# A change to a kernel

A Trainium2 kernel in raw Bass. Each change is traced through the code before it is run; then its result is given, and at the end why.

## The inputs

From the reference program:

~~~python
kernel_name = 'mk_recurrent_d1_jaxref_r4_81f34e'
~~~

The reference program's inputs, by name, type and shape:

~~~text
L0_attn_x: float32 [16, 512, 256]
L0_attn_conv_dw_w: float32 [256, 1, 3]
L0_attn_conv_dw_b: float32 [256]
L0_attn_conv_pw_w: float32 [256, 256]
L0_attn_conv_pw_b: float32 [256]
L0_attn_conv_norm_g: float32 [256]
L0_attn_gru_norm_g: float32 [256]
L0_attn_gru_w: float32 [512, 256]
L0_attn_ff_norm_g: float32 [256]
L0_attn_ff_w1: float32 [1024, 256]
L0_attn_ff_b1: float32 [1024]
L0_attn_ff_w2: float32 [256, 1024]
L0_attn_ff_b2: float32 [256]
L0_ffn_w_gate: float32 [704, 256]
L0_ffn_w_up: float32 [704, 256]
L0_ffn_w_down: float32 [256, 704]
~~~

## The kernel

This version passes the check below. Parts that the changes do not touch are left out, as marked.

~~~python
import concourse.bass as bass
from concourse import mybir
from contextlib import ExitStack
F32 = mybir.dt.float32
F32R = mybir.dt.float32r
BF16 = mybir.dt.bfloat16
I16 = mybir.dt.uint16
ALU = mybir.AluOpType
ACT = mybir.ActivationFunctionType
AX = mybir.AxisListType
P = 128
LN_EPS = 1e-5
NORM_FLOOR_SQ = 1e-24
FP4_BLOCK = 16
FP4_MAX = 6.0
SCALE_FLOOR = 1e-12
UNIT = 2.0 ** -63
HALF_CODE = 32
CODE_MASK = 0xFFC0
NUDGE = 1.0 + 2.0 ** -22
class Steps:
    def __init__(self, sem):
        self.sem, self.base, self.n = sem, 0, 0
    def start(self, base):
        self.base, self.n = base, 0
    def mark(self, instruction):
        self.n += 1
        instruction.then_inc(self.sem, 1)
        return self.base + self.n
def mixed_recurrent_kernel(nc, x, columns, pw_t, gru_t, w1_t, w2_t, w_gate, w_up, w_down, identity, out):
    B, L, D = x.shape
    T = L // P
    KD = D // P
    NF = w1_t.shape[1]
    KF = NF // P
    NI = w_gate.shape[0]
    HALF = NI // 2
    KI = -(-NI // P)
    LAST = NI - (KI - 1) * P
    NBD, NBI = D // FP4_BLOCK, NI // FP4_BLOCK
    NFULL = NI // P
    WT = 2 * NFULL + 1
    assert B % 2 == 0 and 2 * LAST == P and KD == 2 and T == 4
    ctx = ExitStack()
    with ctx:
        def sb(name, shape, dt=F32):
            return ctx.enter_context(nc.sbuf_tensor(name, shape, dt))
        def ps(name, shape, dt=F32):
            return ctx.enter_context(nc.psum_tensor(name, shape, dt))
        def sem(name):
            return ctx.enter_context(nc.semaphore(name))
# ... lines 52 to 82 left out
        xq_hi = sb("xq_hi", [P, KD, L], F32R)
        xq_lo = sb("xq_lo", [P, KD, L], F32R)
# ... lines 85 to 98 left out
        sl = sb("sl", [P, 2, HALF])
        hid = sb("hid", [P, T, NI])
# ... lines 101 to 116 left out
        gu_rows = hid[:].rearrange("p t n -> p (t n)")[:, 0:WT * D].rearrange("p (t d) -> p t d", d=D)
        gu_ps = ps("gu_ps", [P, 2, 2, 512])
        w_ps = ps("w_ps", [P, 4, 512])
        ld_x = sem("x_loaded")
# ... lines 121 to 154 left out
        bc_done = sem("bc_done")
        xs_ready = sem("xs_ready")
        xshi_ready = sem("xshi_ready")
        xslo_ready = sem("xslo_ready")
        gate_done = sem("gate_done")
        hidden_done = sem("hidden_done")
        coef_ready = sem("coef_ready")
# ... lines 162 to 166 left out
        gelu_ready = sem("gelu_ready")
        ff2_done = sem("ff2_done")
        sg_ready = sem("sg_ready")
        out_ready = sem("out_ready")
        last_ready = sem("last_ready")
        stored = sem("stored")
        gu_done = sem("gu_done")
        silu_ready = sem("silu_ready")
        hid_ready = sem("hid_ready")
        hq_ready = sem("hq_ready")
        hqt_done = sem("hqt_done")
        hqthi_ready = sem("hqthi_ready")
        hqtlo_ready = sem("hqtlo_ready")
        dn_done = sem("dn_done")
        g_ready = sem("g_ready")
        dve_step = sem("dve_step")
        pool_step = sem("pool_step")
        x_v = x.rearrange("b (t p) d -> b p t d", p=P)
        out_v = out.rearrange("b (t p) d -> b p t d", p=P)
        block = ctx.enter_context(nc.Block())
        scaled_weights = ((ld_gru, gru_f, gru_hi, gru_lo), (ld_w1, w1_f, w1_hi, w1_lo))
        def ff1_bank(j):
            return gu_ps[:, 1 - j // 2 % 2, j % 2, :]
        hqt_ps = (w_ps[:, 2:4, :].rearrange("p b n -> p (b n)")[:, 0:KI * P]
                  .rearrange("p (k n) -> p k n", n=P))
        def weight_places(p, dst):
            bank = w_ps[:, 2 + p % 2, :].rearrange("p (k t n) -> p k t n", k=KD, t=2)
            places = []
            for t in range(min(2, WT - 2 * p)):
                r = 2 * p + t
                if r < 2 * NFULL:
                    at = r // NFULL * NI + r % NFULL * P
                    places.append((dst[:, :, at:at + P], bank[:, :, t, :]))
                else:
                    for u in range(2):
                        at = u * NI + NFULL * P
                        places.append((dst[:, :, at:at + LAST], bank[:, :, t, u * LAST:(u + 1) * LAST]))
            return places
        def over_chunks(engine, body):
            body(0, 0, False, True)
            with engine.Fori(0, (B - 2) // 2) as i:
                body(i * 2 + 1, 1, True, True)
                body(i * 2 + 2, 0, True, True)
            return body(B - 1, 1, True, False)
        @block.sync
        def _(sp):
# ... lines 213 to 222 left out
            def load(c):
                sp.wait_ge(xn_ready, c)
                sp.dma_start(x_in[:], x_v[c]).then_inc(ld_x, 16)
            def store(c):
                sp.wait_ge(out_ready, c + 1)
                sp.dma_start(out_v[c], o[:]).then_inc(stored, 16)
# ... lines 229 to 240 left out
        def _(pool):
# ... lines 242 to 246 left out
            def layernorm_scales(c, base):
                steps.start(base)
                pool.wait_ge(stats_ready, c + 1)
                TT = nc.gpsimd.tensor_tensor
                TT(rstd[:], ln_in[:], neg_half[:], ALU.pow).then_inc(rstd_ready, 1)
                pool.wait_ge(rstd_ready, c + 1)
                n = steps.mark(TT(rms_t[:, 1, :], rms_t[:, 0, :], rstd[:], ALU.mult))
                pool.wait_ge(pool_step, n)
                n = steps.mark(TT(rms_t[:, 2, :], rms_t[:, 1, :], rstd[:], ALU.mult))
                pool.wait_ge(pool_step, n)
                TT(rms0[:], rms_t[:, 2, :], neg_half[:], ALU.pow).then_inc(rms0_ready, 1)
            def rms_scale(n):
                pool.wait_ge(ss_ready, n + 1)
                nc.gpsimd.tensor_tensor(inv_rms[:], ss_row[:], neg_half[:], ALU.pow).then_inc(inv_ready, 1)
            def output_sum(c, parity):
                pool.wait_ge(sg_ready, T * (c + 1))
                pool.wait_ge(xres_ready, 16 * (c + 1))
                nc.gpsimd.tensor_tensor(o[:], o[:], x_res[:, parity], ALU.add).then_inc(out_ready, 1)
            layernorm_scales(0, 1)
            for j, (_, src, hi, lo) in enumerate(scaled_weights):
                for k in range(KD):
                    pool.wait_ge(whi_ready, KD * j + k + 1)
                    nc.gpsimd.tensor_tensor(lo[:, k, :], src[:, k, :], hi[:, k, :].bitcast(F32),
                                            ALU.subtract).then_inc(wlo_ready, 1)
            def body(c, parity, tail, front):
                rms_scale(c * 2)
                if front:
                    layernorm_scales(c + 1, 1 + (c + 1) * 2)
                rms_scale(c * 2 + 1)
                if tail:
                    output_sum(c - 1, 1 - parity)
            over_chunks(pool, body)
        @block.vector
        def _(dve):
            V = nc.vector
            steps = Steps(dve_step)
            def blocks(ap, nb):
                return ap.rearrange("p (b k) -> p b k", k=FP4_BLOCK)
            def spread(ap, nb):
                return ap.unsqueeze(2).to_broadcast([P, nb, FP4_BLOCK])
            def fp4_scales(src, nb):
                am, scale, wide, inv = q_amax[:, 0:nb], q_scale[:, 0:nb], q_wide[:, 0:nb], q_inv[:, 0:nb]
                s = steps.mark(V.tensor_reduce(am, blocks(src, nb), AX.X, ALU.max, apply_absolute_value=True))
                dve.wait_ge(dve_step, s)
                s = steps.mark(V.tensor_scalar(wide, am, NUDGE / FP4_MAX / UNIT, SCALE_FLOOR * NUDGE / UNIT,
                                               ALU.mult, ALU.max))
                V.tensor_scalar(scale, am, 1.0 / FP4_MAX / UNIT, SCALE_FLOOR / UNIT, ALU.mult, ALU.max)
                dve.wait_ge(dve_step, s)
                return steps.mark(V.reciprocal(inv, wide))
            def fp4_ratios(src, nb, scales):
                dve.wait_ge(dve_step, scales)
                return steps.mark(V.scalar_tensor_tensor(blocks(q_y[:, 0:nb * FP4_BLOCK], nb), blocks(src, nb),
                                                         UNIT, spread(q_inv[:, 0:nb], nb), ALU.mult, ALU.mult))
            def fp4_round(nb, ratios):
                n = nb * FP4_BLOCK
                high_half = q_y[:, 0:n].bitcast(I16).rearrange("p (n h) -> p n h", h=2)[:, :, 1]
                dve.wait_ge(dve_step, ratios)
                s = steps.mark(V.tensor_scalar(q_e[:, 0:n], high_half, HALF_CODE, None, ALU.add))
                dve.wait_ge(dve_step, s)
                return steps.mark(V.tensor_scalar(q_m[:, 0:n], q_e[:, 0:n], CODE_MASK, None, ALU.bitwise_and))
            def fp4_values(dst, nb, rounded):
                dve.wait_ge(dve_step, rounded)
                return V.scalar_tensor_tensor(blocks(dst, nb), blocks(q_m[:, 0:nb * FP4_BLOCK].bitcast(BF16), nb),
                                              1.0 / UNIT, spread(q_scale[:, 0:nb], nb), ALU.mult, ALU.mult)
            def quantise(src, dst, nb):
                rounded = fp4_round(nb, fp4_ratios(src, nb, fp4_scales(src, nb)))
                return fp4_values(dst, nb, rounded)
            def front_moments(c):
                dve.wait_ge(ld_x, 16 * (c + 1))
                for t in range(T):
                    last = V.bn_stats(stats[:, t, :], x_in[:, t, :])
                s = steps.mark(last)
                dve.wait_ge(dve_step, s)
                V.memset(carrier[:], 0.0)
                for t in range(T):
                    last = V.bn_aggr(moments[:, t, :], stats[:, t, :])
                s = steps.mark(last)
                dve.wait_ge(dve_step, s)
                var = moments[:, :, 1]
                V.tensor_scalar(ln_in[:], var, 1.0, LN_EPS, ALU.mult, ALU.add)
                V.tensor_scalar(rms_t[:, 0, :], var, 1.0, NORM_FLOOR_SQ * LN_EPS / D, ALU.mult,
                                ALU.max).then_inc(stats_ready, 1)
            def front_rows(c):
                dve.wait_ge(rstd_ready, c + 1)
                dve.wait_ge(pw_done, KD * c)
                dve.wait_ge(xc_ready, c)
                for t in range(T):
                    last = V.tensor_scalar(xn[:, t, :], x_in[:, t, :], moments[:, t, 0:1],
                                           rstd[:, t:t + 1], ALU.subtract, ALU.mult)
                last.then_inc(xn_ready, 1)
                dve.wait_ge(xn_ready, c + 1)
            def front_fp4(c):
                dve.wait_ge(xqt_done, KD * c)
                flat = lambda a: a[:].rearrange("p t d -> p (t d)")
                quantise(flat(xn), flat(xq), T * NBD).then_inc(xq_ready, 1)
            def front_taps(c):
                for k in range(KD):
                    dve.wait_ge(y0_ready, KD * c + k + 1)
                    tap = lambda j: w_ps[:, k, 0:L - (2 - j)]
                    s = steps.mark(V.scalar_tensor_tensor(y[:, k, 1:L], tap(1), dww[:, k, 1:2], y[:, k, 1:L],
                                                          ALU.mult, ALU.add))
                    dve.wait_ge(dve_step, s)
                    V.scalar_tensor_tensor(y[:, k, 2:L], tap(0), dww[:, k, 0:1], y[:, k, 2:L],
                                           ALU.mult, ALU.add).then_inc(y_ready, 1)
            def front_fp4_low(c):
                for k in range(KD):
                    dve.wait_ge(xqhi_ready, KD * c + k + 1)
                    V.tensor_tensor(xq_lo[:, k, :], gu_ps[:, 1, k, :], xq_hi[:, k, :].bitcast(F32),
                                    ALU.subtract).then_inc(xqlo_ready, 1)
            def hidden(c, t, h):
                dve.wait_ge(silu_ready, 2 * T * c + 2 * t + h + 1)
                V.tensor_tensor(hid[:, t, h * HALF:(h + 1) * HALF], sl[:, h, :],
                                gu_ps[:, h, 1, 0:HALF], ALU.mult).then_inc(hid_ready, 1)
            def hidden_scales(c, t):
                dve.wait_ge(hid_ready, 2 * T * c + 2 * t + 2)
                return fp4_scales(hid[:, t, :], NBI)
            def hidden_values(c, t, rounded):
                dve.wait_ge(hqt_done, KD + T * c + t - 1)
                fp4_values(hq[:, t % 2, 0:NI], NBI, rounded).then_inc(hq_ready, 1)
            def hidden_low(c, t):
                dve.wait_ge(hqthi_ready, T * c + t + 1)
                dve.wait_ge(dn_done, T * c + t)
                V.tensor_tensor(hqt_lo[:], hqt_ps, hqt_hi[:].bitcast(F32), ALU.subtract).then_inc(hqtlo_ready, 1)
            def add_squares(n):
                dve.wait_ge(sq_ready, KD * (n + 1))
                V.tensor_tensor(sqs[:], sq[:, 0, :], sq[:, 1, :], ALU.add).then_inc(sqs_ready, 1)
            def clamp_sums(n, bank):
                dve.wait_ge(ss_done, n + 1)
                V.tensor_scalar(ss_row[:], bank[:, 0:T], 1.0 / D, NORM_FLOOR_SQ / D, ALU.mult,
                                ALU.max).then_inc(ss_ready, 1)
            def scaled(n, src, bank, ready):
                dve.wait_ge(bc_done, n + 1)
                dve.wait_ge(*ready)
                for k in range(KD):
                    V.tensor_tensor(xs[:, k, :], bank, src[:, k, :], ALU.mult).then_inc(xs_ready, 1)
            def scaled_low(n):
                for k in range(KD):
                    dve.wait_ge(xshi_ready, KD * n + k + 1)
                    V.tensor_tensor(xs_lo[:, k, :], xs[:, k, :], xs_hi[:, k, :].bitcast(F32),
                                    ALU.subtract).then_inc(xslo_ready, 1)
            def recurrence(c, k):
                dve.wait_ge(sigh_ready, KD * c + k + 1)
                V.scalar_tensor_tensor(cand[:, k, :], gu_ps[:, k, 1, :], 0.5, cand[:, k, :],
                                       ALU.add, ALU.max).then_inc(cand_ready, 1)
                dve.wait_ge(cand_ready, KD * c + k + 1)
                s = steps.mark(V.tensor_tensor(cand[:, k, :], cand[:, k, :], take[:, k, :], ALU.mult))
                dve.wait_ge(dve_step, s)
                s = steps.mark(V.tensor_tensor_scan(x2[:, k, :], keep[:, k, :], cand[:, k, :], 0.0,
                                                    ALU.mult, ALU.add))
                dve.wait_ge(dve_step, s)
                V.tensor_tensor(x2[:, k, :], x2[:, k, :], x1[:, k, :], ALU.add).then_inc(x2_ready, 1)
            def weight_low(p):
                dve.wait_ge(wqhi_ready, p + 1)
                for (lo, src), (hi, _) in zip(weight_places(p, gu_lo), weight_places(p, gu_hi)):
                    last = V.tensor_tensor(lo, src, hi.bitcast(F32), ALU.subtract)
                last.then_inc(wqlo_ready, 1)
            def output(c, t, bank):
                dve.wait_ge(ff2_done, T * c + t + 1)
                if t == 0:
                    dve.wait_ge(stored, 16 * c + 16)
                V.tensor_tensor(o[:, t, :], bank[:, 0:D], g[:, t, :], ALU.mult).then_inc(sg_ready, 1)
            V.memset(carrier[:], 0.0).then_inc(stored, 16)
            dve.wait_ge(ld_const, 32)
            s = steps.mark(V.tensor_scalar(gains[:], gains[:], 1.0, None, ALU.add))
            dve.wait_ge(dve_step, s)
            for k in range(KD):
                last = V.tensor_scalar(dww[:, k, :], dww[:, k, :], gains[:, 0, k:k + 1], None, ALU.mult)
            last.then_inc(small_ready, 1)
            dve.wait_ge(small_ready, 1)
# ... lines 416 to 432 left out
            def down_weight(e):
                dve.wait_ge(wqt_done, NFULL + e)
                quantise(dn_rows[:, e, :], hq[:, e, 0:NI], NBI).then_inc(wq_ready, 1)
            def down_weight_low(e):
                dve.wait_ge(dnhi_ready, e + 1)
                cut = slice(e * P, (e + 1) * P)
                V.tensor_tensor(dn_lo[:, :, cut], hqt_ps, dn_hi[:, :, cut].bitcast(F32),
                                ALU.subtract).then_inc(dnlo_ready, 1)
            prologue_steps = steps.n
            quant = 6
            chunk_steps = 4 * quant + 2 * KD + (2 + quant) + KD
            first_steps = chunk_steps - 2
            def body(c, parity, tail, front):
                steps.start(prologue_steps + first_steps + (c - 1) * chunk_steps if tail else prologue_steps)
                if tail:
                    hidden_values(c - 1, 1, fp4_round(NBI, steps.base))
                hidden(c, 0, 0)
                hidden(c, 0, 1)
                if tail:
                    scales = hidden_scales(c - 1, 2)
                hidden(c, 1, 0)
                add_squares(c * 2)
                if tail:
                    hidden_low(c - 1, 1)
                hidden(c, 1, 1)
                if tail:
                    ratios = fp4_ratios(hid[:, 2, :], NBI, scales)
                else:
                    down_weight(0)
                clamp_sums(c * 2, w_ps[:, 0, :])
                if tail:
                    rounded = fp4_round(NBI, ratios)
                hidden(c, 2, 0)
                if tail:
                    hidden_values(c - 1, 2, rounded)
                    scales = hidden_scales(c - 1, 3)
                hidden(c, 2, 1)
                if tail:
                    ratios = fp4_ratios(hid[:, 3, :], NBI, scales)
                    hidden_low(c - 1, 2)
                else:
                    down_weight_low(0)
                    down_weight(1)
                scaled(c * 2, x1, w_ps[:, 1, :], (x1_ready, KD * (c + 1)))
                if tail:
                    dve.wait_ge(dve_step, ratios)
                hidden(c, 3, 0)
                scaled_low(c * 2)
                if tail:
                    rounded = fp4_round(NBI, ratios)
                hidden(c, 3, 1)
                if tail:
                    hidden_values(c - 1, 3, rounded)
                else:
                    down_weight_low(1)
                if front:
                    front_moments(c + 1)
                recurrence(c, 0)
                if tail:
                    hidden_low(c - 1, 3)
                recurrence(c, 1)
                add_squares(c * 2 + 1)
                if tail:
                    output(c - 1, 0, w_ps[:, 0, :])
                clamp_sums(c * 2 + 1, gu_ps[:, 0, 0, :])
                if front:
                    front_rows(c + 1)
                scales = hidden_scales(c, 0)
                scaled(c * 2 + 1, x2, gu_ps[:, 0, 1, :], (x2_ready, KD * (c + 1)))
                scaled_low(c * 2 + 1)
                if tail:
                    output(c - 1, 1, w_ps[:, 1, :])
                ratios = fp4_ratios(hid[:, 0, :], NBI, scales)
                hidden_values(c, 0, fp4_round(NBI, ratios))
                if tail:
                    output(c - 1, 2, w_ps[:, 2, :])
                    output(c - 1, 3, w_ps[:, 3, :])
                if front:
                    front_fp4(c + 1)
                    front_taps(c + 1)
                ratios = fp4_ratios(hid[:, 1, :], NBI, hidden_scales(c, 1))
                hidden_low(c, 0)
                if front:
                    front_fp4_low(c + 1)
                    assert steps.n == (chunk_steps if tail else first_steps), steps.n
                return ratios
            ratios = over_chunks(dve, body)
            for t in range(1, T):
                if t > 1:
                    ratios = fp4_ratios(hid[:, t, :], NBI, hidden_scales(B - 1, t))
                hidden_values(B - 1, t, fp4_round(NBI, ratios))
                hidden_low(B - 1, t)
            for t in range(T):
                dve.wait_ge(g_ready, T * (B - 1) + t + 1)
                output(B - 1, t, gu_ps[:, t // 2, t % 2, :])
                dve.wait_ge(sg_ready, T * (B - 1) + t + 1)
                if t == 0:
# ... lines 530 to 532 left out
        def _(act):
            A = nc.scalar
# ... lines 535 to 537 left out
            act.dma_start(gru_f, gru_t.rearrange("(t p) n -> p t n", p=P)).then_inc(ld_gru, 16)
            def front_xc(c):
                act.wait_ge(xn_ready, c + 1)
                act.wait_ge(rms0_ready, c + 1)
                act.wait_ge(xct_done, KD * c)
                for t in range(T):
                    last = A.activation(xc[:, t, :], xn[:, t, :], ACT.Copy, scale=rms0[:, t:t + 1])
                last.then_inc(xc_ready, 1)
            def front_y(c):
                for k in range(KD):
                    act.wait_ge(xct_done, KD * c + k + 1)
                    act.wait_ge(pw_done, KD * c)
                    A.activation(y[:, k, :], w_ps[:, k, :], ACT.Identity, bias=biases[:, 0, k:k + 1],
                                 scale=dww[:, k, 2:3]).then_inc(y0_ready, 1)
            def front_xq(c):
                for k in range(KD):
                    act.wait_ge(xqt_done, KD * c + k + 1)
                    act.wait_ge(gu_done, 2 * T * c)
                    A.copy(xq_hi[:, k, :], gu_ps[:, 1, k, :]).then_inc(xqhi_ready, 1)
            def conv_residual(c):
                for k in range(KD):
                    act.wait_ge(pw_done, KD * c + k + 1)
                    act.wait_ge(x2_ready, KD * c)
                    A.activation(x1[:, k, :], w_ps[:, k, :], ACT.Identity,
                                 bias=biases[:, 1, k:k + 1]).then_inc(x1_ready, 1)
            def residual_squares(c):
                for k in range(KD):
                    act.wait_ge(pw_done, KD * c + k + 1)
                    act.wait_ge(sqs_ready, 2 * c)
                    act.wait_ge(xslo_ready, 2 * KD * c)
                    A.activation(sq[:, k, :], w_ps[:, k, :], ACT.Square,
                                 bias=biases[:, 1, k:k + 1]).then_inc(sq_ready, 1)
            def squares(n, ready, c, src):
                for k in range(KD):
                    act.wait_ge(ready, KD * c + k + 1)
                    act.wait_ge(sqs_ready, n)
                    act.wait_ge(xslo_ready, KD * n)
                    A.activation(sq[:, k, :], src[:, k, :], ACT.Square).then_inc(sq_ready, 1)
            def silu_gate(c, t, halves=(0, 1)):
                for h in halves:
                    n = 2 * T * c + 2 * t + h
                    act.wait_ge(gu_done, n + 1)
                    if not (isinstance(c, int) and n < 2):
                        act.wait_ge(hid_ready, n - 1)
                    A.activation(sl[:, h, :], gu_ps[:, h, 0, 0:HALF], ACT.Silu).then_inc(silu_ready, 1)
            def high_part(n, readers):
                for k in range(KD):
                    act.wait_ge(xs_ready, KD * n + k + 1)
                    act.wait_ge(*readers)
                    A.copy(xs_hi[:, k, :], xs[:, k, :]).then_inc(xshi_ready, 1)
            def hq_columns(c, t):
                act.wait_ge(hqt_done, KD + T * c + t + 1)
                act.wait_ge(dn_done, T * c + t)
                A.copy(hqt_hi[:], hqt_ps).then_inc(hqthi_ready, 1)
            def silu_f(c, t, bank=w_ps[:, 2, :]):
                act.wait_ge(dn_done, T * c + t + 1)
                if t == 0:
                    act.wait_ge(sg_ready, T * c)
                A.activation(g[:, t, :], bank[:, 0:D], ACT.Silu).then_inc(g_ready, 1)
            def gate(c, k):
                act.wait_ge(gate_done, KD * c + k + 1)
                act.wait_ge(x2_ready, KD * c)
                A.activation(keep[:, k, :], gu_ps[:, k, 0, :], ACT.Sigmoid, scale=-1.0)
                A.activation(take[:, k, :], gu_ps[:, k, 0, :], ACT.Sigmoid).then_inc(coef_ready, 1)
                act.wait_ge(hidden_done, KD * c + k + 1)
                A.activation(cand[:, k, :], gu_ps[:, k, 1, :], ACT.Sigmoid).then_inc(sigh_ready, 1)
            def biased_residual(c):
                for k in range(KD):
                    act.wait_ge(ff2_done, T * c)
                    A.activation(x2b[:, k, :], x2[:, k, :], ACT.Identity,
                                 bias=biases[:, 2, k:k + 1]).then_inc(x2b_ready, 1)
            def gelus(c, tiles):
                act.wait_ge(ff2_done, T * c)
                for j in tiles:
                    act.wait_ge(ff1_done, KF * c + j + 1)
                    A.activation(act1[:, j, :], ff1_bank(j), ACT.Gelu,
                                 bias=b1c[:, j:j + 1]).then_inc(gelu_ready, 1)
            def keep_x(c, parity):
                if not (isinstance(c, int) and c < 2):
                    act.wait_ge(out_ready, c - 1)
                act.wait_ge(xres_ready, 16 * c)
                act.dma_start(x_res[:, parity], x_v[c]).then_inc(xres_ready, 16)
            act.wait_ge(ld_const, 32)
            act.wait_ge(small_ready, 1)
            keep_x(0, 0)
            front_xc(0)
            front_y(0)
            for j, (load, src, _, _) in enumerate(scaled_weights):
# ... lines 626 to 639 left out
            def down_columns(e):
                act.wait_ge(hqt_done, e + 1)
                A.copy(dn_hi[:, :, e * P:(e + 1) * P], hqt_ps).then_inc(dnhi_ready, 1)
            def body(c, parity, tail, front):
                conv_residual(c)
                silu_gate(c, 0)
                if tail:
                    hq_columns(c - 1, 1)
                residual_squares(c)
                silu_gate(c, 1)
                if tail:
                    silu_f(c - 1, 1)
                silu_gate(c, 2)
                if tail:
                    hq_columns(c - 1, 2)
                else:
                    down_columns(0)
                high_part(c * 2, (ff1_done, KF * c))
                silu_gate(c, 3, (0,))
                if tail:
                    silu_f(c - 1, 2)
                else:
                    down_columns(1)
                silu_gate(c, 3, (1,))
                gate(c, 0)
                gate(c, 1)
                if tail:
                    hq_columns(c - 1, 3)
                squares(c * 2 + 1, x2_ready, c, x2)
                if tail:
                    silu_f(c - 1, 3)
                if front:
                    front_xc(c + 1)
                high_part(c * 2 + 1, (hidden_done, KD * (c + 1)))
                biased_residual(c)
                gelus(c, range(KF // 2))
                if front:
                    front_y(c + 1)
                gelus(c, range(KF // 2, KF))
                hq_columns(c, 0)
                if front:
                    front_xq(c + 1)
                silu_f(c, 0, w_ps[:, 2 if front else 0, :])
                if front:
                    keep_x(c + 1, 1 - parity)
            over_chunks(act, body)
# ... lines 686 to 689 left out
        def _(pe):
            M = nc.tensor
            def product(psum, left, right, first, last):
                if isinstance(left, tuple):
                    terms = ((left[0], right[0]), (left[0], right[1]), (left[1], right[0]))
                else:
                    terms = ((left, right),)
                for i, (l, r) in enumerate(terms):
                    done = M.matmul(psum, l, r, start=first and i == 0, stop=last and i == len(terms) - 1)
                return done
            def front_transposes(c, src, ready, k, bank, done):
                pe.wait_ge(ready, c + 1)
                for t in range(T):
                    last = M.transpose(bank[:, t * P:(t + 1) * P], src[:, t, k * P:(k + 1) * P], ident[:])
                last.then_inc(done, 1)
            def front_xc(c):
                for k in range(KD):
                    front_transposes(c, xc, xc_ready, k, w_ps[:, k, :], xct_done)
            def pointwise(c):
                for e in range(KD):
                    pe.wait_ge(y_ready, KD * (c + 1))
                    for t in range(T):
                        M.matmul(w_ps[:, e, t * P:(t + 1) * P], xn[:, t, e * P:(e + 1) * P], ident[:],
                                 is_transpose=True, start=t == 0, stop=False)
                    for k in range(KD):
                        last = product(w_ps[:, e, :], pw[:, k, e * P:(e + 1) * P], y[:, k, :], False, k == KD - 1)
                    last.then_inc(pw_done, 1)
            def gate_up(c, t, h):
                n = 2 * T * c + 2 * t + h
                if t == 0:
                    pe.wait_ge(xqhi_ready, KD * (c + 1))
                    pe.wait_ge(xqlo_ready, KD * (c + 1))
                    pe.wait_ge(gelu_ready, KF * c)
                else:
                    pe.wait_ge(hid_ready, n - 1)
                tok = slice(t * P, (t + 1) * P)
                for u in range(2):
                    cut = slice(u * NI + h * HALF, u * NI + (h + 1) * HALF)
                    for k in range(KD):
                        last = product(gu_ps[:, h, u, 0:HALF], (xq_hi[:, k, tok], xq_lo[:, k, tok]),
                                       (gu_hi[:, k, cut], gu_lo[:, k, cut]), k == 0, k == KD - 1)
                last.then_inc(gu_done, 1)
            def sum_squares(n, bank, free):
                pe.wait_ge(sqs_ready, n + 1)
                pe.wait_ge(*free)
                for t in range(T):
                    last = M.matmul(bank[:, t:t + 1], sqs[:, t * P:(t + 1) * P], ones[:, 0:1],
                                    start=True, stop=True)
                last.then_inc(ss_done, 1)
            def spread_scale(n, bank, free):
                pe.wait_ge(inv_ready, n + 1)
                pe.wait_ge(*free)
                for t in range(T):
                    last = M.transpose(bank[:, t * P:(t + 1) * P], inv_rms[:, t:t + 1].to_broadcast([P, P]),
                                       ident[:])
                last.then_inc(bc_done, 1)
            def hq_transposes(c, t, free):
                pe.wait_ge(hq_ready, T * c + t + 1)
                pe.wait_ge(*free)
                for k in range(KI):
                    last = M.transpose(w_ps[:, 2 + k // 4, k % 4 * P:(k % 4 + 1) * P],
                                       hq[:, t % 2, k * P:(k + 1) * P], ident[:])
                last.then_inc(hqt_done, 1)
            def down(c, t, bank=w_ps[:, 2, :]):
                pe.wait_ge(hqthi_ready, T * c + t + 1)
                pe.wait_ge(hqtlo_ready, T * c + t + 1)
                for k in range(KI):
                    last = product(bank[:, 0:D], (hqt_hi[:, k, :], hqt_lo[:, k, :]),
                                   (dn_hi[:, k, :], dn_lo[:, k, :]), k == 0, k == KI - 1)
                last.then_inc(dn_done, 1)
            def gru(c, k):
                pe.wait_ge(xshi_ready, KD * (2 * c + 1))
                pe.wait_ge(xslo_ready, KD * (2 * c + 1))
                pe.wait_ge(hid_ready, 2 * T * (c + 1) - 1 + k)
                for which, done in ((1, gate_done), (0, hidden_done)):
                    at = which * D + k * P
                    for q in range(KD):
                        last = product(gu_ps[:, k, 1 - which, :],
                                       (gru_hi[:, q, at:at + P], gru_lo[:, q, at:at + P]),
                                       (xs_hi[:, q, :], xs_lo[:, q, :]), q == 0, q == KD - 1)
                    last.then_inc(done, 1)
            def ff1(c, tiles):
                pe.wait_ge(xshi_ready, KD * (2 * c + 2))
                pe.wait_ge(xslo_ready, KD * (2 * c + 2))
                for j in tiles:
                    if j >= 4:
                        pe.wait_ge(gelu_ready, KF * c + j - 3)
                    for q in range(KD):
                        last = product(ff1_bank(j),
                                       (w1_hi[:, q, j * P:(j + 1) * P], w1_lo[:, q, j * P:(j + 1) * P]),
                                       (xs_hi[:, q, :], xs_lo[:, q, :]), q == 0, q == KD - 1)
                    last.then_inc(ff1_done, 1)
            def ff2(c, t, bank, free):
                pe.wait_ge(gelu_ready, KF * (c + 1))
                pe.wait_ge(x2b_ready, KD * (c + 1))
                if free:
                    pe.wait_ge(*free)
                tok = slice(t * P, (t + 1) * P)
                for k in range(KD):
                    M.matmul(bank[:, k * P:(k + 1) * P], x2b[:, k, tok], ident[:], is_transpose=True,
                             start=k == 0, stop=False)
                for j in range(KF):
                    last = product(bank[:, 0:D], act1[:, j, tok], w2[:, j, :], False, j == KF - 1)
                last.then_inc(ff2_done, 1)
            pe.wait_ge(ld_const, 32)
            front_xc(0)
            for k in range(KD):
                front_transposes(0, xq, xq_ready, k, gu_ps[:, 1, k, :], xqt_done)
            pe.wait_ge(ld_pw, 16)
            pointwise(0)
            for p in range(NFULL + 1):
                tiles = min(2, WT - 2 * p)
# ... lines 802 to 815 left out
            def down_weight(e):
                pe.wait_ge(wq_ready, NFULL + 2 + e)
                pe.wait_ge(dnlo_ready, e)
                for k in range(KI):
                    last = M.transpose(w_ps[:, 2 + k // 4, k % 4 * P:(k % 4 + 1) * P],
                                       hq[:, e, k * P:(k + 1) * P], ident[:])
                last.then_inc(hqt_done, 1)
            def body(c, parity, tail, front):
                gate_up(c, 0, 0)
                gate_up(c, 0, 1)
                if tail:
                    hq_transposes(c - 1, 1, (g_ready, T * c - 3))
                gate_up(c, 1, 0)
                gate_up(c, 1, 1)
                sum_squares(c * 2, w_ps[:, 0, :], (x1_ready, KD * (c + 1)))
                if tail:
                    down(c - 1, 1)
                gate_up(c, 2, 0)
                gate_up(c, 2, 1)
                spread_scale(c * 2, w_ps[:, 1, :], (x1_ready, KD * (c + 1)))
                if tail:
                    hq_transposes(c - 1, 2, (g_ready, T * c - 2))
                else:
                    down_weight(0)
                gate_up(c, 3, 0)
                if tail:
                    down(c - 1, 2)
                gate_up(c, 3, 1)
                if not tail:
                    down_weight(1)
                gru(c, 0)
                gru(c, 1)
                if tail:
                    hq_transposes(c - 1, 3, (g_ready, T * c - 1))
                    ff2(c - 1, 0, w_ps[:, 0, :], (ss_ready, 2 * c + 1))
                    down(c - 1, 3)
                sum_squares(c * 2 + 1, gu_ps[:, 0, 0, :], (coef_ready, KD * c + 1))
                if tail:
                    ff2(c - 1, 1, w_ps[:, 1, :], (xs_ready, KD * (2 * c + 1)))
                spread_scale(c * 2 + 1, gu_ps[:, 0, 1, :], (cand_ready, KD * c + 1))
                if tail:
                    ff2(c - 1, 2, w_ps[:, 2, :], (g_ready, T * c))
                    ff2(c - 1, 3, w_ps[:, 3, :], (hqtlo_ready, T * c))
                ff1(c, range(KF // 2))
                if not tail:
                    pe.wait_ge(dnlo_ready, KD)
                if front:
                    if tail:
                        pe.wait_ge(sg_ready, T * c - 2)
                    front_xc(c + 1)
                ff1(c, range(KF // 2, KF))
                hq_transposes(c, 0, (sg_ready, T * c))
                if front:
                    pe.wait_ge(gelu_ready, KF * c + KF - 2)
                    for k in range(KD):
                        front_transposes(c + 1, xq, xq_ready, k, gu_ps[:, 1, k, :], xqt_done)
                else:
                    ff2(c, 0, gu_ps[:, 0, 0, :], None)
                if front:
                    pointwise(c + 1)
                down(c, 0, w_ps[:, 2 if front else 0, :])
            over_chunks(pe, body)
            for t in range(1, T):
                hq_transposes(B - 1, t, (hqtlo_ready, T * (B - 1) + t))
                ff2(B - 1, t, gu_ps[:, t // 2, t % 2, :], None)
                if t >= 2:
                    pe.wait_ge(g_ready, T * (B - 1) + t - 1)
                down(B - 1, t, w_ps[:, t % 2, :])
def kernel(**inputs):
    import numpy as np
    import concourse.bacc as bacc
# ... lines 887 to 890 left out
    B, L, D = x.shape
    KD = D // P
    def as_columns(v):
        return v.reshape(-1, P).T
    taps = a["attn_conv_dw_w"][:, 0, :].reshape(KD, P, 3).transpose(1, 0, 2).reshape(P, KD * 3)
    columns = np.concatenate([taps] + [as_columns(a[n]) for n in (
# ... lines 897 to 912 left out
    args = [nc.dram_tensor(n, v.shape, mb.dt.from_np(v.dtype), kind="ExternalInput").ap()
            for n, v in arrays.items()]
    out = nc.dram_tensor("out_dram", x.shape, mb.dt.float32, kind="ExternalOutput").ap()
    mixed_recurrent_kernel(nc, *args, out)
    result = run_bass_kernel_spmd(nc, [arrays], core_ids=[0])
    return result.results[0]["out_dram"]
~~~

## The check

Each version is built for the chip and then run in the instruction-level simulator with its race detector on. The run must end, and the outputs must be finite and agree with the reference within bounds. A version can fail by a data race, a semaphore race, a deadlock, NaN or inf, wrong values, a read of memory that it has not written, or a refusal by the build. The simulator fills memory that was never written with NaN and refuses most reads of bytes that still belong to an earlier tile. The race detector takes semaphore waits and drains, with what follows from them, as order. Queue order serves between TensorE's matmuls and transposes, except in the row-tile case below; on another engine it does not order a compute instruction's write after an earlier compute instruction's read, whatever the distance. It also counts as data races, when nothing orders them, two engines on one PSUM bank and 32-partition quadrant, reads included; two matmuls from different row tiles of one tiling mode into one bank and quadrant; and two Pool instructions in which different Q7 cores both read or both write the same 16 partitions, the cores being counted from each operand's start partition. A wait on an engine's compute instruction covers its earlier compute instructions. Most reads of SBUF or PSUM bytes last written under another tensor's name are refused, padding included.

## Change 1, to the kernel above

~~~diff
--- before.py
+++ after.py
@@ -189,6 +189,8 @@
             return gu_ps[:, 1 - j // 2 % 2, j % 2, :]
         hqt_ps = (w_ps[:, 2:4, :].rearrange("p b n -> p (b n)")[:, 0:KI * P]
                   .rearrange("p (k n) -> p k n", n=P))
+        def ff2_place(c, t):
+            return t + 1 if t < 2 or isinstance(c, int) and c == B - 1 else 6 - t
         def weight_places(p, dst):
             bank = w_ps[:, 2 + p % 2, :].rearrange("p (k t n) -> p k t n", k=KD, t=2)
             places = []
@@ -353,12 +355,13 @@
                     dve.wait_ge(xqhi_ready, KD * c + k + 1)
                     V.tensor_tensor(xq_lo[:, k, :], gu_ps[:, 1, k, :], xq_hi[:, k, :].bitcast(F32),
                                     ALU.subtract).then_inc(xqlo_ready, 1)
-            def hidden(c, t, h):
-                dve.wait_ge(silu_ready, 2 * T * c + 2 * t + h + 1)
-                V.tensor_tensor(hid[:, t, h * HALF:(h + 1) * HALF], sl[:, h, :],
-                                gu_ps[:, h, 1, 0:HALF], ALU.mult).then_inc(hid_ready, 1)
+            def hidden(c, t):
+                dve.wait_ge(silu_ready, T * c + t + 1)
+                dve.wait_ge(gu_done, 2 * (T * c + t) + 2)
+                V.tensor_tensor(hid[:, t, :].rearrange("p (h n) -> p h n", h=2), sl[:],
+                                gu_ps[:, 1, :, 0:HALF], ALU.mult).then_inc(hid_ready, 1)
             def hidden_scales(c, t):
-                dve.wait_ge(hid_ready, 2 * T * c + 2 * t + 2)
+                dve.wait_ge(hid_ready, T * c + t + 1)
                 return fp4_scales(hid[:, t, :], NBI)
             def hidden_values(c, t, rounded):
                 dve.wait_ge(hqt_done, KD + T * c + t - 1)
@@ -401,7 +404,7 @@
                     last = V.tensor_tensor(lo, src, hi.bitcast(F32), ALU.subtract)
                 last.then_inc(wqlo_ready, 1)
             def output(c, t, bank):
-                dve.wait_ge(ff2_done, T * c + t + 1)
+                dve.wait_ge(ff2_done, T * c + ff2_place(c, t))
                 if t == 0:
                     dve.wait_ge(stored, 16 * c + 16)
                 V.tensor_tensor(o[:, t, :], bank[:, 0:D], g[:, t, :], ALU.mult).then_inc(sg_ready, 1)
@@ -446,15 +449,13 @@
                 steps.start(prologue_steps + first_steps + (c - 1) * chunk_steps if tail else prologue_steps)
                 if tail:
                     hidden_values(c - 1, 1, fp4_round(NBI, steps.base))
-                hidden(c, 0, 0)
-                hidden(c, 0, 1)
+                hidden(c, 0)
                 if tail:
                     scales = hidden_scales(c - 1, 2)
-                hidden(c, 1, 0)
                 add_squares(c * 2)
                 if tail:
                     hidden_low(c - 1, 1)
-                hidden(c, 1, 1)
+                hidden(c, 1)
                 if tail:
                     ratios = fp4_ratios(hid[:, 2, :], NBI, scales)
                 else:
@@ -462,35 +463,32 @@
                 clamp_sums(c * 2, w_ps[:, 0, :])
                 if tail:
                     rounded = fp4_round(NBI, ratios)
-                hidden(c, 2, 0)
+                hidden(c, 2)
                 if tail:
                     hidden_values(c - 1, 2, rounded)
-                    scales = hidden_scales(c - 1, 3)
-                hidden(c, 2, 1)
-                if tail:
-                    ratios = fp4_ratios(hid[:, 3, :], NBI, scales)
-                    hidden_low(c - 1, 2)
                 else:
                     down_weight_low(0)
                     down_weight(1)
                 scaled(c * 2, x1, w_ps[:, 1, :], (x1_ready, KD * (c + 1)))
                 if tail:
+                    scales = hidden_scales(c - 1, 3)
+                scaled_low(c * 2)
+                if tail:
+                    ratios = fp4_ratios(hid[:, 3, :], NBI, scales)
                     dve.wait_ge(dve_step, ratios)
-                hidden(c, 3, 0)
-                scaled_low(c * 2)
-                if tail:
+                hidden(c, 3)
+                if tail:
+                    hidden_low(c - 1, 2)
                     rounded = fp4_round(NBI, ratios)
-                hidden(c, 3, 1)
-                if tail:
                     hidden_values(c - 1, 3, rounded)
                 else:
                     down_weight_low(1)
                 if front:
                     front_moments(c + 1)
                 recurrence(c, 0)
+                recurrence(c, 1)
                 if tail:
                     hidden_low(c - 1, 3)
-                recurrence(c, 1)
                 add_squares(c * 2 + 1)
                 if tail:
                     output(c - 1, 0, w_ps[:, 0, :])
@@ -505,8 +503,8 @@
                 ratios = fp4_ratios(hid[:, 0, :], NBI, scales)
                 hidden_values(c, 0, fp4_round(NBI, ratios))
                 if tail:
+                    output(c - 1, 3, w_ps[:, 3, :])
                     output(c - 1, 2, w_ps[:, 2, :])
-                    output(c - 1, 3, w_ps[:, 3, :])
                 if front:
                     front_fp4(c + 1)
                     front_taps(c + 1)
@@ -573,13 +571,10 @@
                     act.wait_ge(sqs_ready, n)
                     act.wait_ge(xslo_ready, KD * n)
                     A.activation(sq[:, k, :], src[:, k, :], ACT.Square).then_inc(sq_ready, 1)
-            def silu_gate(c, t, halves=(0, 1)):
-                for h in halves:
-                    n = 2 * T * c + 2 * t + h
-                    act.wait_ge(gu_done, n + 1)
-                    if not (isinstance(c, int) and n < 2):
-                        act.wait_ge(hid_ready, n - 1)
-                    A.activation(sl[:, h, :], gu_ps[:, h, 0, 0:HALF], ACT.Silu).then_inc(silu_ready, 1)
+            def silu_gate(c, t):
+                act.wait_ge(gu_done, 2 * (T * c + t) + 1)
+                act.wait_ge(hid_ready, T * c + t)
+                A.activation(sl[:], gu_ps[:, 0, :, 0:HALF], ACT.Silu).then_inc(silu_ready, 1)
             def high_part(n, readers):
                 for k in range(KD):
                     act.wait_ge(xs_ready, KD * n + k + 1)
@@ -655,21 +650,20 @@
                 else:
                     down_columns(0)
                 high_part(c * 2, (ff1_done, KF * c))
-                silu_gate(c, 3, (0,))
+                silu_gate(c, 3)
                 if tail:
                     silu_f(c - 1, 2)
                 else:
                     down_columns(1)
-                silu_gate(c, 3, (1,))
                 gate(c, 0)
                 gate(c, 1)
                 if tail:
                     hq_columns(c - 1, 3)
                 squares(c * 2 + 1, x2_ready, c, x2)
+                if front:
+                    front_xc(c + 1)
                 if tail:
                     silu_f(c - 1, 3)
-                if front:
-                    front_xc(c + 1)
                 high_part(c * 2 + 1, (hidden_done, KD * (c + 1)))
                 biased_residual(c)
                 gelus(c, range(KF // 2))
@@ -705,8 +699,8 @@
             def front_xc(c):
                 for k in range(KD):
                     front_transposes(c, xc, xc_ready, k, w_ps[:, k, :], xct_done)
-            def pointwise(c):
-                for e in range(KD):
+            def pointwise(c, parts=range(KD)):
+                for e in parts:
                     pe.wait_ge(y_ready, KD * (c + 1))
                     for t in range(T):
                         M.matmul(w_ps[:, e, t * P:(t + 1) * P], xn[:, t, e * P:(e + 1) * P], ident[:],
@@ -714,19 +708,20 @@
                     for k in range(KD):
                         last = product(w_ps[:, e, :], pw[:, k, e * P:(e + 1) * P], y[:, k, :], False, k == KD - 1)
                     last.then_inc(pw_done, 1)
-            def gate_up(c, t, h):
-                n = 2 * T * c + 2 * t + h
+            def gate_up(c, t, u):
                 if t == 0:
                     pe.wait_ge(xqhi_ready, KD * (c + 1))
                     pe.wait_ge(xqlo_ready, KD * (c + 1))
                     pe.wait_ge(gelu_ready, KF * c)
-                else:
-                    pe.wait_ge(hid_ready, n - 1)
+                elif u == 0:
+                    pe.wait_ge(silu_ready, T * c + t)
+                else:
+                    pe.wait_ge(hid_ready, T * c + t)
                 tok = slice(t * P, (t + 1) * P)
-                for u in range(2):
+                for h in range(2):
                     cut = slice(u * NI + h * HALF, u * NI + (h + 1) * HALF)
                     for k in range(KD):
-                        last = product(gu_ps[:, h, u, 0:HALF], (xq_hi[:, k, tok], xq_lo[:, k, tok]),
+                        last = product(gu_ps[:, u, h, 0:HALF], (xq_hi[:, k, tok], xq_lo[:, k, tok]),
                                        (gu_hi[:, k, cut], gu_lo[:, k, cut]), k == 0, k == KD - 1)
                 last.then_inc(gu_done, 1)
             def sum_squares(n, bank, free):
@@ -760,7 +755,7 @@
             def gru(c, k):
                 pe.wait_ge(xshi_ready, KD * (2 * c + 1))
                 pe.wait_ge(xslo_ready, KD * (2 * c + 1))
-                pe.wait_ge(hid_ready, 2 * T * (c + 1) - 1 + k)
+                pe.wait_ge(*((silu_ready, T * (c + 1)), (hid_ready, T * (c + 1)))[k])
                 for which, done in ((1, gate_done), (0, hidden_done)):
                     at = which * D + k * P
                     for q in range(KD):
@@ -838,24 +833,24 @@
                 else:
                     down_weight(0)
                 gate_up(c, 3, 0)
+                gate_up(c, 3, 1)
                 if tail:
                     down(c - 1, 2)
-                gate_up(c, 3, 1)
-                if not tail:
+                else:
                     down_weight(1)
                 gru(c, 0)
                 gru(c, 1)
                 if tail:
                     hq_transposes(c - 1, 3, (g_ready, T * c - 1))
                     ff2(c - 1, 0, w_ps[:, 0, :], (ss_ready, 2 * c + 1))
+                    ff2(c - 1, 1, w_ps[:, 1, :], (xs_ready, KD * (2 * c + 1)))
+                sum_squares(c * 2 + 1, gu_ps[:, 0, 0, :], (coef_ready, KD * c + 1))
+                if tail:
                     down(c - 1, 3)
-                sum_squares(c * 2 + 1, gu_ps[:, 0, 0, :], (coef_ready, KD * c + 1))
-                if tail:
-                    ff2(c - 1, 1, w_ps[:, 1, :], (xs_ready, KD * (2 * c + 1)))
                 spread_scale(c * 2 + 1, gu_ps[:, 0, 1, :], (cand_ready, KD * c + 1))
                 if tail:
+                    ff2(c - 1, 3, w_ps[:, 3, :], (hqtlo_ready, T * c))
                     ff2(c - 1, 2, w_ps[:, 2, :], (g_ready, T * c))
-                    ff2(c - 1, 3, w_ps[:, 3, :], (hqtlo_ready, T * c))
                 ff1(c, range(KF // 2))
                 if not tail:
                     pe.wait_ge(dnlo_ready, KD)
@@ -872,8 +867,10 @@
                 else:
                     ff2(c, 0, gu_ps[:, 0, 0, :], None)
                 if front:
-                    pointwise(c + 1)
+                    pointwise(c + 1, (0,))
                 down(c, 0, w_ps[:, 2 if front else 0, :])
+                if front:
+                    pointwise(c + 1, (1,))
             over_chunks(pe, body)
             for t in range(1, T):
                 hq_transposes(B - 1, t, (hqtlo_ready, T * (B - 1) + t))
~~~

### Trace

1. The diff, hunk by hunk.
- `ff2_place`: new helper giving the rank of an ff2 within its chunk.
- DVE `hidden(c, t)`: one instruction per tile, reading `sl[:]` and `gu_ps[:, 1, :, 0:HALF]`, waiting on `silu_ready` and `gu_done`; `hidden_scales` recounted.
- DVE `output`: waits `ff2_done` by rank.
- DVE body: hidden calls merged; tile-3 scales and ratios, `hidden_low(c - 1, 2)`, `hidden_low(c - 1, 3)` moved; output 3 before output 2.
- ACT `silu_gate`: one instruction over `gu_ps[:, 0, :, 0:HALF]`.
- ACT body: `silu_gate(c, 3)` whole; `front_xc(c + 1)` ahead of `silu_f(c - 1, 3)`.
- PE: `pointwise` takes parts; `gate_up(c, t, u)` puts u on the first bank index; `gru` waits split.
- PE body: `down(c - 1, 2)` after all of gate_up 3; ff2 order 0, 1, 3, 2; `down(c - 1, 3)` after sum_squares; pointwise split around `down(c, 0)`.

2. Shapes and operands. `sl` is [P, 2, HALF]. `hid[:, t, :]` viewed as h=2 gives [P, 2, HALF], and the PSUM slice is [P, 2, HALF] over two banks. Each matmul still targets one bank. The Trainium skill's advanced-details page says trn2 may read multiple PSUM banks with one instruction. DVE has one PSUM tensor input. The operands are legal.

3. Do the gu_ps banks collide? Gate is in [0,0],[0,1] and up in [1,0],[1,1].
- At c=0, t=0, PE makes `gu_done` 1 after gate and 2 after up. ACT waits 1 and reads only [0,*] while PE writes [1,*]. DVE waits 2 and reads [1,*].
- `gate_up(0, 1, 0)` waits `silu_ready` 1, so [0,*] is free; `gate_up(0, 1, 1)` waits `hid_ready` 1, so [1,*] is free.
- At c=1, t=3 (T=4), silu waits `gu_done` 15 and `hid_ready` 7; hidden waits `silu_ready` 8 and `gu_done` 16.
- At t=0, gate_up waits `xqhi_ready`, `xqlo_ready` and `gelu_ready, KF * c`, clearing xq readers in [1,*] and gelu readers everywhere.
- The PSUM page's bank × quadrant rule is therefore kept.

4. Is `gru` still safe? `gru(c, 0)` writes [0,0],[0,1], last read by silu 3, and waits `silu_ready, T * (c + 1)`. `gru(c, 1)` writes [1,*], last read by hidden 3, and waits `hid_ready, T * (c + 1)`. Both close. `front_xq` waits `gu_done, 2 * T * c`; there are still eight increments per chunk.

5. Can `sl` or `hid` be overwritten early? silu t waits `hid_ready, T * c + t`, meaning every earlier hidden has completed.
- hid tile 0: its ratios are waited on by fp4_round in the previous body.
- hid tile 1: `fp4_round(NBI, steps.base)` waits that ratios mark before `hidden(c, 0)`.
- hid tile 2: fp4_round waits before `hidden(c, 2)`.
- hid tile 3: `dve.wait_ge(dve_step, ratios)` stands directly before `hidden(c, 3)`.
- In chunk 0, the gu_rows alias was read by quantising whose products feed the gate matmuls; the joining prologue lines are partly left out, and no printed line makes the new write start earlier than `gu_done` 2.

6. The quantiser scratch. `hidden_scales(c - 1, 3)` follows `hidden_values(c - 1, 2)`, which reads q_scale and q_m. fp4_scales waits for its own reduce before rewriting q_wide and q_scale, and that wait covers the earlier DVE instruction. Then ratios waits scales, round waits ratios, and values waits round. Six marks per quantisation and two per recurrence remain, so the `steps.n` assertion still holds.

7. ff2 ranks. PE now finishes 0, 1, 3, 2. `ff2_place` gives t=0→1, 1→2, 2→4, 3→3. In `body(B - 1)`, `output(c - 1, ...)` has c-1=B-2, so the permuted rank is used, matching that body's PE order. Chunk B-1 runs 0 to 3 in order, and the int test gives t+1. In Fori c is not an int, so the permuted rank applies. Ranks agree throughout.

8. Does output 3 read `g[:, 3]` too early? Formerly ff2 2, with `(g_ready, T * c)`, preceded ff2 3 on PE. Now ff2 3 waits only `(hqtlo_ready, T * c)`, so `ff2_done` rank 3 does not imply silu_f 3. Another route exists. ACT issues `silu_f(c - 1, 3)` before `high_part(c * 2 + 1, ...)`, and DVE runs `scaled_low(c * 2 + 1)`, whose `dve.wait_ge(xshi_ready, KD * n + k + 1)` precedes output 3. By the check's rule a wait on an engine's compute instruction covers its earlier compute instructions, so g tile 3 is ordered.

9. w_ps banks in the new order. ff2 1 writes bank 1 after `xs_ready`, so `scaled(c * 2)` has read it. ff2 3 writes bank 3 after `hqtlo_ready, T * c`, hence after hidden_low 3, itself after hq_columns 3. silu_f 3 meanwhile reads bank 2. ff2 2 rewrites bank 2 only after `g_ready, T * c`. `hq_transposes(c, 0)` waits `sg_ready, T * c`, all four outputs. `front_xc` waits `T * c - 2`, outputs 0 and 1, still the first two.

10. Deadlock around tile 2 and 3, middle trip. DVE issues values 2, scaled, scales 3, scaled_low, ratios 3, hidden 3, hidden_low 2. scaled needs spread_scale, which precedes hq_transposes 2 on PE. scaled_low needs ACT high_part, which follows hq_columns 2; its transposes need values 2, already issued, and silu_f 1, earlier on ACT. hidden 3 needs silu 3 and both gate_up 3, which precede down 2. down 2 needs hidden_low 2, after hidden 3. No cycle.

11. Deadlock around the ACT swap. ACT `front_xc(c + 1)` needs xn from front_rows, after clamp_sums, output 0 and add_squares. Those need squares (ACT, earlier), ff2 0 and `sum_squares(c * 2 + 1)`, which PE issues before down 3. hidden_low 3 needs hq_columns 3, before squares on ACT, and hq_transposes 3, before ff2 0. front_rows also needs `pw_done, KD * (c + 1)` from the preceding pointwise and Pool's `rstd_ready`, which follows front_moments. Then silu_f 3 needs down 3, whose inputs are ready. No cycle.

12. First chunk: DVE down_weight(0) feeds PE down_weight(0), then down_columns(0) and down_weight_low(0). `scaled(0)` follows clamp_sums, and high_part follows down_columns(0). `gate_up(0, 3, 1)` waits `hid_ready` 3, set by `hidden(0, 2)`, before down_weight_low(0). It advances.

13. Split pointwise. Part 0 waits `y_ready`, freeing both banks. `down(c, 0)` needs hidden_low 0, issued after front_taps, and hq_columns 0, before front_xq. Part 1 still precedes the next gate_up. xn and y are rewritten only after `pw_done` reaches both parts.

14. Weighing: counts, banks and cycles all closed. The riskiest new access is output 3's read of `g[:, 3, :]`, closed by the `xshi_ready` wait in `scaled_low(c * 2 + 1)`. Left-out prologue lines leave a small remainder. The forecast is a pass.

Verdict before the run: it passes the check (chance of passing: 88 in 100).

### Result

The version passed the check. It also gave the right result on a Trainium2 chip.

## Why change 1 passed

A near version failed with a data race:

~~~text
RaceCondition: Single-core race (core 0)
READ(hid) without proper synchronization with prior op WRITE(hid) which is DVE instruction #204, but this READ is only synchronized with DVE instructions through #201.
Prior Instruction I-687 : DVE TensorTensor wait:S[gu_done]>=R[DVE_tmp_684] out=[dt.float32@hid_set+2112:[[2816, 128], [1, 704]]] in=[dt.float32@sl_set:[[704, 128], [1, 704]], dt.float32@gu_ps_set+1024:[[2048, 128], [512, 2], [1, 352]]] op=AluOpType.mult  update:S[hid_ready]++1
[cut]
~~~

From that version to this one:

~~~diff
--- before.py
+++ after.py
@@ -474,8 +474,11 @@
                     scales = hidden_scales(c - 1, 3)
                 scaled_low(c * 2)
+                if tail:
+                    ratios = fp4_ratios(hid[:, 3, :], NBI, scales)
+                    dve.wait_ge(dve_step, ratios)
                 hidden(c, 3)
                 if tail:
                     hidden_low(c - 1, 2)
-                    rounded = fp4_round(NBI, fp4_ratios(hid[:, 3, :], NBI, scales))
+                    rounded = fp4_round(NBI, ratios)
                     hidden_values(c - 1, 3, rounded)
                 else:
~~~

The most fragile reuse is `hid[:, 3, :]`. In the tail, `fp4_ratios(hid[:, 3, :], NBI, scales)` still needs chunk c-1's row, while `hidden(c, 3)` overwrites that row with chunk c. This version issues the ratios first, then `dve.wait_ge(dve_step, ratios)`, then `hidden(c, 3)`. The old row has been read before the write may start.

The near version put the ratios after `hidden(c, 3)`. The message's write is at `hid_set+2112`, which is 3 × 704, so tile 3, and it updates `hid_ready`. The read is that `fp4_ratios`, the one printed reader of tile 3 in the chunk loop that does not itself wait on `hid_ready`: its only wait is on `scales`, the mark of the reciprocal. After that reciprocal come two `scaled_low` subtractions and then hidden, which fits #201, 202, 203 and write #204. Nothing made the read wait for #204. Even with a wait it would have read chunk c's row against chunk c-1's scales; that version's values were not run to a comparison.

The deciding rule is the check's: only waits and drains order a DVE instruction after another. The VectorE page agrees that its DRAIN does not make a same-engine read after write safe. Before the change the same protection stood in `dve.wait_ge(dve_step, ratios)` ahead of `hidden(c, 3, 0)`.

The trace in hindsight. The forecast was right. Step 5 decided the point the near version broke: it placed `dve.wait_ge(dve_step, ratios)` "directly before `hidden(c, 3)`". Step 14 ranked output 3's read of `g[:, 3, :]` as riskiest; its closing `xshi_ready` wait holds. Recounted: the c=1, t=3 waits are 15, 7, 8 and 16, and the ff2 ranks are 1, 2, 4, 3. Step 5's remark on chunk 0's `gu_rows` alias rested partly on left-out prologue lines; the pass, in the simulator and on the chip, settles that doubt for this version.

To carry over. When a merged or moved write refills a buffer that the previous trip still reads, check that the last old reader is issued before the write and that a wait that covers that reader, or an explicit drain, stands between them, even on one VectorE queue.
